# Order of the VectorE work list in a software-pipelined attention + FFN kernel with shared PSUM banks

A Trainium2 kernel in raw Bass, reviewed for correctness before it was run.

## The reference

~~~python
import numpy as np
import jax
import jax.numpy as jnp
def _softmax(x, axis=-1):
    return jax.nn.softmax(x, axis=axis)
def _gelu(x):
    return jax.nn.gelu(x, approximate=True)
def _silu(x):
    return jax.nn.silu(x)
def _sigmoid(x):
    return jax.nn.sigmoid(x)
def _layernorm(x, axis=-1, eps=1e-05):
    m = jnp.mean(x, axis=axis, keepdims=True)
    v = jnp.var(x, axis=axis, keepdims=True)
    return (x - m) / jnp.sqrt(v + eps)
def _scatter_add(tgt, idx, src, axis=0):
    return tgt.at[idx].add(src)
def _segment_sum(src, seg, n):
    return jax.ops.segment_sum(src, seg, n)
kernel_name = 'mk_seq_postln_d1_jaxref_r2_ef2616'
def setup_inputs(seed: int=0):
    np.random.seed(seed)
    _w = jnp.asarray
    def _L0_attn_setup():
        import jax, jax.numpy as jnp
        import numpy as np
        B, N, D = (4, 2048, 512)
        H, M = (16, 128)
        DH = D // H
        def _feature_map(t, omega):
            t_omega = jnp.einsum('bhnd,dm->bhnm', t, omega)
            norm_sq = 0.5 * jnp.sum(t * t, axis=-1, keepdims=True)
            return jnp.exp(t_omega - norm_sq)
        key = jax.random.key(seed)
        ks = jax.random.split(key, 6)
        x = jax.random.normal(ks[0], (B, N, D), dtype=jnp.float32)
        Wqkv = jax.random.normal(ks[1], (D, 3 * D), dtype=jnp.float32) * 0.02
        bqkv = jnp.zeros((3 * D,), dtype=jnp.float32)
        Wout = jax.random.normal(ks[2], (D, D), dtype=jnp.float32) * 0.02
        bout = jnp.zeros((D,), dtype=jnp.float32)
        omega = jax.random.normal(ks[3], (DH, M), dtype=jnp.float32)
        return {'x': x, 'Wqkv': Wqkv, 'bqkv': bqkv, 'Wout': Wout, 'bout': bout, 'omega': omega}
    _L0_attn_in = _L0_attn_setup()
    def _L0_ffn_setup():
        import jax, jax.numpy as jnp
        import numpy as np
        R = 64
        key = jax.random.key(seed)
        k1, k2, k3 = jax.random.split(key, 3)
        B, S, D_IN, D_OUT = (8, 2048, 512, 512)
        x = jax.random.normal(k1, (B, S, D_IN), dtype=jnp.float32)
        weight = jax.random.normal(k2, (D_OUT, D_IN), dtype=jnp.float32) * (1.0 / np.sqrt(D_IN))
        disha = jax.random.normal(k3, (R, D_OUT), dtype=jnp.float32) * 0.01
        return {'x': x, 'weight': weight, 'disha': disha}
    _L0_ffn_in = _L0_ffn_setup()
    _d = {'L0_attn_x': _L0_attn_in['x'], 'L0_attn_Wqkv': _L0_attn_in['Wqkv'], 'L0_attn_bqkv': _L0_attn_in['bqkv'], 'L0_attn_Wout': _L0_attn_in['Wout'], 'L0_attn_bout': _L0_attn_in['bout'], 'L0_attn_omega': _L0_attn_in['omega'], 'L0_ffn_weight': _L0_ffn_in['weight'], 'L0_ffn_disha': _L0_ffn_in['disha']}
    _x0 = _d['L0_attn_x']
    _d['L0_attn_x'] = jax.random.normal(jax.random.fold_in(jax.random.key(seed), 1), (8, 2048, 512), dtype=_x0.dtype)
    del _x0
    return _d
def reference(L0_attn_x, L0_attn_Wqkv, L0_attn_bqkv, L0_attn_Wout, L0_attn_bout, L0_attn_omega, L0_ffn_weight, L0_ffn_disha):
    def _L0_attn_ref(x, Wqkv, bqkv, Wout, bout, omega):
        import jax, jax.numpy as jnp
        import numpy as np
        B, N, D = (4, 2048, 512)
        H, M = (16, 128)
        DH = D // H
        def _feature_map(t, omega):
            t_omega = jnp.einsum('bhnd,dm->bhnm', t, omega)
            norm_sq = 0.5 * jnp.sum(t * t, axis=-1, keepdims=True)
            return jnp.exp(t_omega - norm_sq)
        b, n, d = x.shape
        qkv = x @ Wqkv + bqkv
        q, k, v = jnp.split(qkv, 3, axis=-1)
        def to_heads(t):
            return t.reshape(b, n, H, DH).transpose(0, 2, 1, 3)
        q, k, v = (to_heads(q), to_heads(k), to_heads(v))
        q_prime = _feature_map(q, omega)
        k_prime = _feature_map(k, omega)
        k_sum = jnp.sum(k_prime, axis=2)
        denominator = jnp.einsum('bhnm,bhm->bhn', q_prime, k_sum)[..., None]
        k_v = jnp.einsum('bhnm,bhnd->bhmd', k_prime, v)
        numerator = jnp.einsum('bhnm,bhmd->bhnd', q_prime, k_v)
        out = numerator / (denominator + 1e-06)
        out = out.transpose(0, 2, 1, 3).reshape(b, n, d)
        return out @ Wout + bout
    def _L0_ffn_ref(x, weight, disha):
        import jax, jax.numpy as jnp
        import numpy as np
        R = 64
        result = jnp.einsum('bsd,od->bso', x, weight)
        r = disha.shape[0]
        pooled = x.reshape(*x.shape[:-1], x.shape[-1] // r, r).sum(axis=-2)
        return result + pooled @ disha
    x = L0_attn_x
    x = _layernorm(x + _L0_attn_ref(x, L0_attn_Wqkv, L0_attn_bqkv, L0_attn_Wout, L0_attn_bout, L0_attn_omega), axis=-1)
    x = _layernorm(x + _L0_ffn_ref(x, L0_ffn_weight, L0_ffn_disha), axis=-1)
    return x
_drawn_inputs = setup_inputs
def setup_inputs(seed=0):
    import zlib
    import numpy as np
    out = dict(_drawn_inputs(seed))
    spreads = {'L0_attn_bqkv': (0.0, 0.1), 'L0_attn_bout': (0.0, 0.1)}
    factors = {}
    for name, (base, spread) in spreads.items():
        noise = np.random.default_rng([zlib.crc32(name.encode()), seed]).standard_normal(out[name].shape)
        drawn = base * np.exp(spread * noise) if base else spread * noise
        out[name] = jnp.asarray(drawn.astype(out[name].dtype))
    for name, factor in factors.items():
        out[name] = (out[name] * factor).astype(out[name].dtype)
    return out
~~~

## The kernel before

This version deadlocked:

~~~text
DeadlockException: Deadlock detected!
simulate(): machine quiescent with 63 timeline(s) still parked — deadlock:
  core 0 I-12210: parked on SemWait { wait: SyncWait { sync_type: semaphore, id: 106, ant_name: Some("vp_done"), wait_mode: sem_ge_imm, wait_value: Some(1), wait_reg: None }, receive_overhead_ns: 8 }
  core 0 I-12212: parked on DeviceAcquire { device: Engine { engine: Activation, component: WAIT_STAGE }, role: OTHER, parts: DeviceParts { mask: 65535, mode: 0 } }
  core 0 I-12214: parked on DeviceAcquire { device: Engine { engine: Activation, component: WAIT_STAGE }, role: OTHER, parts: DeviceParts { mask: 65535, mode: 0 } }
  core 0 I-12216: parked on DeviceAcquire { device: Engine { engine: Activation, component: WAIT_STAGE }, role: OTHER, parts: DeviceParts { mask: 65535, mode: 0 } }
  core 0 I-12218: parked on DeviceAcquire { device: Engine { engine: Activation, component: WAIT_STAGE }, role: OTHER, parts: DeviceParts { mask: 65535, mode: 0 } }
  core 0 I-1227: parked on DeviceAcquire { device: Engine { engine: PE, component: WAIT_STAGE }, role: OTHER, parts: DeviceParts { mask: 65535, mode: 0 } }
  core 0 I-1227: parked on SemWait { wait: SyncWait { sync_type: semaphore, id: 112, ant_name: Some("k_lo"), wait_mode: sem_ge_imm, wait_value: Some(4), wait_reg: None }, receive_overhead_ns: 29 }
  core 0 I-1228: parked on DeviceAcquire { device: Engine { engine: PE, component: WAIT_STAGE }, role: OTHER, parts: DeviceParts { mask: 65535, mode: 0 } }
[cut]
~~~

~~~python
from contextlib import ExitStack
import concourse.bass as bass
from concourse import mybir
F32 = mybir.dt.float32
F16 = mybir.dt.float16
BF16 = mybir.dt.bfloat16
ALU = mybir.AluOpType
ACT = mybir.ActivationFunctionType
B, N, D = 8, 2048, 512
H, M = 16, 128
DH = D // H
P = 128
CHUNK = 512
CPB = N // CHUNK
TPC = CHUNK // P
KB = D // P
G = D // P
HPG = H // G
HALF = CHUNK // 2
W1 = DH + 1
WS = 16.0
NORM_MIN = -60000.0
STACK = 98
MOVES = 16 * (3 * HPG + 2 * G)
LN_EPS = 1e-5
DEN_EPS = 1e-6
ORDER = """
FF1'. KF7' KV6' FF1' AT2'
KP0. KF8' KV7' KP0 NM6'
QP0. Z1' QP0 NM7' KF9' KV8'
WO2'. KF10' KV9' WO2'
KP1. AT3' QF0 KF11' KV10' KP1 QF1
WO3'. Y2' QF2 KF12' KV11' WO3' YT2' QF3
KP2. QF4 KF13' KV12' KP2 QF5
FF2'. QF6 KF14' KV13' Y3' FF2' YT3'
KP3. QF7 KF15' KV14' Z2' KP3
QP1. KN KV15' KFIN' QP1
FF3'. NM0 FF3' NM1
VP0. AT0 Z3' VP0 NM2
WO0. NM3 WO0 KF0
VP1. AT1 QF8 VP1 QF9 KF1 KV0 Y0
WO1. YT0 QF10 KF2 WO1 QF11 KV1
QP2. QF12 KF3 QP2 QF13 KV2
VP2. QF14 KF4 Y1 KV3 VP2 QF15 YT1
FF0. KF5 KV4 FF0
QP3. NM4 Z0 QP3 XS KF6 KV5
VP3. NM5 VP3 QN
"""
def pieces(text):
    out = []
    for word in text.split():
        kind = word.rstrip(".'0123456789")
        index = int(word[len(kind):].rstrip(".'") or 0)
        halved = kind in ("KP", "VP", "QP", "WO", "FF")
        out.append((kind, index, "first" if word.endswith(".") else "last" if halved else "all",
                    int("'" in word)))
    return out
def later(order, kinds):
    keyed = [(n + kinds.get(p[0], 0) + (0.5 if p[0] in kinds else 0), p) for n, p in enumerate(order)]
    return [p for _, p in sorted(keyed, key=lambda x: x[0])]
PE_ORDER = pieces(ORDER)
ENDED = [p for p in PE_ORDER if p[2] != "first"]
ACT_ORDER = ENDED
DVE_ORDER = later(ENDED, {"KP": 1, "VP": 1, "QP": 1, "KF": 1, "QF": 1, "AT": 1, "YT": 1})
SP_ORDER = pieces("""
NRQ' XT ST1' LX1 STK NRK ST2' LX2 ST3' LX3 STQ ST0 LXN0
""")
A_KINDS = ("KP", "VP", "KN", "KF", "KV", "KFIN", "XS", "XT", "STK", "NRK")
Q_KINDS = ("QP", "QN", "STQ", "NRQ", "LXN")
def build(nc, xt, x, wqkv, bqk, bv, wout, bout, omega, wffn, disha, out):
    ctx = ExitStack()
    with ctx:
        def sb(name, shape, dt):
            return ctx.enter_context(nc.sbuf_tensor(name, shape, dt))
        def ps(name):
            return ctx.enter_context(nc.psum_tensor(name, [P, 512], F32))
        def sem(name):
            return ctx.enter_context(nc.semaphore(name))
        wqkv_hi, wqkv_lo = (sb(f"wqkv_{s}", [P, KB, 3 * D], F16) for s in ("hi", "lo"))
        wout_hi, wout_lo = (sb(f"wout_{s}", [P, KB, D], F16) for s in ("hi", "lo"))
        wffn_hi, wffn_lo = (sb(f"wffn_{s}", [P, KB, D], F16) for s in ("hi", "lo"))
        xt_f = sb("xt_f", [P, KB, CHUNK], F32)
        xt_hi, xt_lo = (sb(f"xt_{s}", [P, CPB, KB, CHUNK], F16) for s in ("hi", "lo"))
        t_hi = {s: sb(f"t_hi_{s}", [P, G, CHUNK], F16) for s in "kq"}
        t_lo = {s: sb(f"t_lo_{s}", [P, G, CHUNK], F16) for s in "kq"}
        half_norm = sb("half_norm", [P, 2, CHUNK], F16)
        stack = {s: sb(f"stack_{s}", [P, HPG, G, CHUNK], F16) for s in "kq"}
        squares = {s: sb(f"squares_{s}", [P, G, CHUNK], F32) for s in "kq"}
        k_feat = sb("k_feat", [P, 2, 512], F32)
        k_feat_lo = sb("k_feat_lo", [P, 2, 512], BF16)
        v_hi = sb("v_hi", [P, TPC, H, W1], F16)
        v_lo = sb("v_lo", [P, TPC, H, DH], F16)
        kv_hi = sb("kv_hi", [P, H, W1], BF16)
        kv_lo = sb("kv_lo", [P, H, W1], BF16)
        q_feat = sb("q_feat", [P, H, HALF], F32)
        q_feat_lo = sb("q_feat_lo", [P, H, HALF], BF16)
        den = sb("den", [P, 2, 8], F32)
        attn = sb("attn", [P, D], F32)
        at_hi, at_lo = (sb(f"at_{s}", [P, KB, P], F16) for s in ("hi", "lo"))
        yt_hi, yt_lo = (sb(f"yt_{s}", [P, 2, KB, P], F16) for s in ("hi", "lo"))
        rows = sb("rows", [P, TPC, D], F32)
        stats = sb("stats", [P, 2, 6], F32)
        mean_var = sb("mean_var", [P, 2, 2, 2], F32)
        rstd = sb("rstd", [P, 2, 2], F32)
        minus_half = sb("minus_half", [P, 1], F32)
        bias_qk = sb("bias_qk", [P, 2 * G], F32)
        bias_qk16 = sb("bias_qk16", [P, 2 * G], F32)
        bias_v16 = sb("bias_v16", [P, D], F32)
        bias_out = sb("bias_out", [P, D], F32)
        omega_f = sb("omega_f", [P, M], F32)
        omega_s = sb("omega_s", [P, M], F16)
        norm_w = sb("norm_w", [P, 32], F32)
        ident = sb("ident", [P, P], F32)
        w_stage = q_feat[:, :, :].rearrange("p h n -> p (h n)").rearrange("p (s n) -> p s n", s=2)
        kv_f = squares["k"][:, :, :].rearrange("p g n -> p (g n)")[:, 0:H * W1].rearrange(
            "p (h w) -> p h w", w=W1)
        k_feat_hi = k_feat[:, :, :].bitcast(BF16)[:, :, 1::2]
        q_feat_hi = q_feat[:, :, :].bitcast(BF16)[:, :, 1::2]
        kv_ps = [ps("kv_ps0"), ps("kv_ps1")]
        bank_a, bank_kf = ps("bank_a"), ps("bank_kf")
        bank_qf, bank_nm = ps("bank_qf"), ps("bank_nm")
        bank_x, bank_y = ps("bank_x"), ps("bank_y")
        def heads(bank):
            return bank[:, 0:8 * W1].rearrange("p (h w) -> p h w", w=W1)
        names = """const_loaded w_ready pool_const dve_const setup kp_done vp_done kn_done kf_done kv_done
            k_hi k_sq k_lo v_hi_done v_lo_done kn_hi kn_lo k_exp kfl kfin fin_a fin_b fin_c k_stacked
            qp_done qn_done qf_done nm_done at_done wo_done yt_done ff_done q_hi q_sq q_lo qn_hi qn_lo
            q_exp qfl q_stacked den_done rec_done normed at_hi_done at_lo_done yt_hi_done yt_lo_done
            xb_done r1_done st1 ag1 var1 rstd1 y_done r2_done st2 ag2 var2 rstd2 z_done
            xt_loaded xt_hi_done xt_lo_done dve_waited sp_waited""".split()
        S = {n: sem(n) for n in names}
        w_loaded = [sem("w_loaded0"), sem("w_loaded1")]
        x_loaded = [sem(f"x_loaded{t}") for t in range(TPC)]
        stored = [sem(f"stored{t}") for t in range(TPC)]
        def wait(eng, name, value):
            if not isinstance(value, int) or value > 0:
                eng.wait_ge(S[name] if isinstance(name, str) else name, value)
        def chunk_of(b, c, kind, back=0):
            first = 0 if kind in A_KINDS else CPB - 1 if kind in Q_KINDS else CPB
            return CPB * b + c - back - first
        def runs(b, c, kind, back=0):
            return not isinstance(b, int) or 0 <= chunk_of(b, c, kind, back) < B * CPB
        def slots(eng, order, step):
            def slot(b, c):
                for kind, i, what, back in order:
                    if runs(b, c, kind, back) and (kind != "KFIN" or (c - back) % CPB == CPB - 1):
                        step(b, c - back, kind, i, what)
            def iteration(b):
                for c in range(CPB):
                    slot(b, c)
            iteration(0)
            iteration(1)
            with eng.Fori(2, B) as b:
                iteration(b)
            iteration(B)
            slot(B, CPB)
        SETUP_JOBS = KB + 2
        block = ctx.enter_context(nc.Block())
        @block.sync
        def _(sp):
            def load_xt(k):
                sp.dma_start(xt_f[:, :, :], xt[k, :, :, :]).then_inc(S["xt_loaded"], 16)
            for kb in range(2):
                sp.dma_start(w_stage[:, kb, 0:3 * D], wqkv[kb * P:(kb + 1) * P, :]).then_inc(w_loaded[kb], 16)
            load_xt(0)
            for r in range(3):
                sp.dma_start(omega_f[DH * r:DH * (r + 1), :], omega).then_inc(S["const_loaded"], 16)
            sp.dma_start(bias_qk[:, :], bqk).then_inc(S["const_loaded"], 16)
            sp.dma_start(bias_v16[:, :], bv.partition_broadcast(P)).then_inc(S["const_loaded"], 16)
            sp.dma_start(bias_out[:, :], bout.partition_broadcast(P)).then_inc(S["const_loaded"], 16)
            for r in range(2):
                sp.dma_start(attn[64 * r:64 * (r + 1), :], disha).then_inc(S["const_loaded"], 16)
            for n in range(2, SETUP_JOBS):
                sp.wait_ge(S["w_ready"], n - 1)
                src = (wqkv[n * P:(n + 1) * P, :] if n < KB else
                       (wout if n == KB else wffn).rearrange("(k p) n -> p k n", p=P))
                dst = w_stage[:, n % 2, 0:3 * D] if n < KB else \
                    w_stage[:, n % 2, :].rearrange("p (k n) -> p k n", k=KB)
                sp.dma_start(dst, src).then_inc(w_loaded[n % 2], 16)
            def carry():
                sp.sem_inc(S["sp_waited"], 1)
            def load_x(b, c, t, n):
                tile = TPC * n + t
                wait(sp, stored[t], 16 * n)
                carry()
                sp.dma_start(rows[:, t, :], x[tile if isinstance(b, int) else sp.snap(tile), :, :]
                             ).then_inc(x_loaded[t], 16)
            def store(b, c, t, n):
                tile = TPC * n + t
                wait(sp, "z_done", tile + 1)
                carry()
                sp.dma_start(out[tile if isinstance(b, int) else sp.snap(tile), :, :], rows[:, t, :]
                             ).then_inc(stored[t], 16)
            def stack_up(s, n, name):
                wait(sp, f"{s}_lo", G * (n + 1))
                carry()
                wait(sp, f"{s}f_done", 16 * n)
                for j in range(HPG):
                    for row, t in enumerate((t_hi[s], t_lo[s], t_hi[s])):
                        sp.dma_start(stack[s][DH * row:DH * (row + 1), j, :, :],
                                     t[DH * j:DH * (j + 1), :, :]).then_inc(S[name], 16)
            def stack_norms(s, n, name):
                wait(sp, f"{s}n_lo", n + 1)
                for g in range(G):
                    for r in range(2):
                        sp.dma_start(stack[s][96 + r:97 + r, :, g, :],
                                     half_norm[32 * g:32 * g + HPG, r, :]).then_inc(S[name], 16)
            def step(b, c, kind, i, what):
                kA, j, jq = 4 * b + c, 4 * b - 4 + c, 4 * b - 3 + c
                if kind == "XT":
                    n = (kA + 1) % (B * CPB)
                    n = n if isinstance(b, int) else sp.snap(n)
                    wait(sp, "xt_lo_done", kA + 1)
                    carry()
                    load_xt(n)
                elif kind == "STK":
                    stack_up("k", kA, "k_stacked")
                elif kind == "NRK":
                    stack_norms("k", kA, "k_stacked")
                elif kind == "STQ":
                    stack_up("q", jq, "q_stacked")
                elif kind == "NRQ":
                    stack_norms("q", jq, "q_stacked")
                elif kind == "LX":
                    load_x(b, c, i, j)
                elif kind == "LXN":
                    load_x(b, c, i, jq)
                elif kind == "ST":
                    store(b, c, i, j)
            slots(sp, SP_ORDER, step)
            for t in range(TPC):
                sp.wait_ge(stored[t], 16 * B * CPB)
            sp.wait_ge(S["xt_loaded"], 16 * (B * CPB + 1))
        @block.tensor
        def _(pe):
            pe.wait_ge(S["setup"], 1)
            pe.wait_ge(S["pool_const"], 2)
            BANK_USERS = (("KP", "VP", "KN"), ("QP", "QN", "AT", "YT"), ("WO", "FF"))
            FREED = {"KP": ("k_lo", 4), "VP": ("v_lo_done", 4), "KN": ("kn_lo", 1), "QP": ("q_lo", 4),
                     "QN": ("qn_lo", 1), "AT": ("at_lo_done", 4), "YT": ("yt_lo_done", 4),
                     "WO": ("r1_done", 4), "FF": ("r2_done", 4)}
            def bank_free(b, c, kind, i):
                users = next(u for u in BANK_USERS if kind in u)
                mine = [p for p in ENDED if p[0] in users]
                at = next(n for n, p in enumerate(mine) if p[:2] == (kind, i))
                slot = c + mine[at][3]
                for before in range(at - 1, at - 1 - 2 * len(mine), -1):
                    k, n, _, back = mine[before % len(mine)]
                    there = slot + before // len(mine)
                    if runs(b, there, k, back):
                        name, per = FREED[k]
                        wait(pe, name, per * chunk_of(b, there, k, back) + n + 1)
                        return
            def twelve(bank, parts, what, done):
                at = [(kb, s, m) for kb in range(KB) for s, m in (("hi", "hi"), ("lo", "hi"), ("hi", "lo"))]
                for n in (range(0, 6) if what == "first" else range(6, 12)):
                    lhs, rhs = parts(*at[n])
                    last = nc.tensor.matmul(bank[:, :], lhs, rhs, start=n == 0, stop=n == 11)
                if what == "last":
                    last.then_inc(S[done], 1)
            w3, xt_p = {"hi": wqkv_hi, "lo": wqkv_lo}, {"hi": xt_hi, "lo": xt_lo}
            at_p, wo_p = {"hi": at_hi, "lo": at_lo}, {"hi": wout_hi, "lo": wout_lo}
            yt_p, wf_p = [{"hi": yt_hi[:, u, :, :], "lo": yt_lo[:, u, :, :]} for u in range(2)], {"hi": wffn_hi, "lo": wffn_lo}
            def norms(done):
                for g in range(G):
                    last = nc.tensor.matmul(bank_x[32 * g:32 * (g + 1), :] if done == "qn_done" else
                                            bank_a[32 * g:32 * (g + 1), :],
                                            norm_w[:, :], squares[done[0]][:, g, :], start=True, stop=True,
                                            skip_group_check=True)
                last.then_inc(S[done], 1)
            def step(b, c, kind, i, what):
                kA, j, jq = 4 * b + c, 4 * b - 4 + c, 4 * b - 3 + c
                if kind == "KP":
                    if what == "first":
                        if i == 0:
                            wait(pe, "xt_lo_done", kA + 1)
                        bank_free(b, c, kind, i)
                    twelve(bank_a, lambda kb, s, m: (w3[s][:, kb, D + P * i:D + P * (i + 1)],
                                                     xt_p[m][:, c % CPB, kb, :]), what, "kp_done")
                elif kind == "VP":
                    if what == "first":
                        bank_free(b, c, kind, i)
                    twelve(bank_a, lambda kb, s, m: (xt_p[s][:, c % CPB, kb, P * i:P * (i + 1)],
                                                     w3[m][:, kb, 2 * D:3 * D]), what, "vp_done")
                elif kind == "KN":
                    wait(pe, "k_sq", G * (kA + 1))
                    bank_free(b, c, kind, i)
                    norms("kn_done")
                elif kind == "KF":
                    t, g = i // G, i % G
                    if i == 0:
                        wait(pe, "k_stacked", MOVES * (kA + 1))
                    wait(pe, "k_exp", 16 * kA + i)
                    for jj in range(HPG):
                        last = nc.tensor.matmul(bank_kf[:, M * jj:M * (jj + 1)],
                                                stack["k"][0:STACK, jj, g, P * t:P * (t + 1)],
                                                omega_s[0:STACK, :], start=True, stop=True)
                    last.then_inc(S["kf_done"], 1)
                elif kind == "KV":
                    t, g = i // G, i % G
                    if g == 0:
                        wait(pe, "v_lo_done", TPC * kA + t + 1)
                    if i == 0 and c == 0:
                        wait(pe, "kfin", b)
                    wait(pe, "kfl", 16 * kA + i + 1)
                    for jj in range(HPG):
                        h = HPG * g + jj
                        o = kv_ps[h // 8]
                        at = W1 * (h % 8)
                        hi = k_feat_hi[:, i % 2, M * jj:M * (jj + 1)]
                        lo = k_feat_lo[:, i % 2, M * jj:M * (jj + 1)]
                        end = c % CPB == CPB - 1 and t == TPC - 1 and h % 8 == 7
                        nc.tensor.matmul(o[:, at:at + W1], hi, v_hi[:, t, h, :],
                                         start=c == 0 and t == 0 and h % 8 == 0, stop=False,
                                         skip_group_check=True)
                        nc.tensor.matmul(o[:, at:at + DH], hi, v_lo[:, t, h, :], start=False, stop=False,
                                         skip_group_check=True)
                        last = nc.tensor.matmul(o[:, at:at + W1], lo, v_hi[:, t, h, :], start=False,
                                                stop=end, skip_group_check=True)
                    last.then_inc(S["kv_done"], 1)
                elif kind == "QP":
                    if what == "first":
                        bank_free(b, c, kind, i)
                    twelve(bank_x, lambda kb, s, m: (w3[s][:, kb, P * i:P * (i + 1)],
                                                     xt_p[m][:, (c + 1) % CPB, kb, :]), what, "qp_done")
                elif kind == "QN":
                    wait(pe, "q_sq", G * (jq + 1))
                    bank_free(b, c, kind, i)
                    norms("qn_done")
                elif kind == "QF":
                    half, pair = i // 8, i % 8
                    if i == 0:
                        wait(pe, "q_stacked", MOVES * (j + 1))
                    wait(pe, "q_exp", 16 * j + i)
                    for e in range(2):
                        hh = 2 * pair + e
                        last = nc.tensor.matmul(bank_qf[:, HALF * e:HALF * (e + 1)], omega_s[0:STACK, :],
                                                stack["q"][0:STACK, hh // G, hh % G,
                                                           HALF * half:HALF * (half + 1)],
                                                start=True, stop=True)
                    last.then_inc(S["qf_done"], 1)
                elif kind == "NM":
                    t, u = i // 2, i % 2
                    wait(pe, "qfl", 16 * j + 8 * (t // 2 + 1))
                    if i == 0:
                        wait(pe, "kfin", b)
                    wait(pe, "normed", 8 * j + i)
                    for hl in range(8):
                        h = 8 * u + hl
                        hh = G * (h % HPG) + h // HPG
                        pos = slice(P * (t % 2), P * (t % 2 + 1))
                        o = bank_nm[:, W1 * hl:W1 * (hl + 1)]
                        nc.tensor.matmul(o, q_feat_hi[:, hh, pos], kv_hi[:, h, :], start=True, stop=False)
                        nc.tensor.matmul(o, q_feat_hi[:, hh, pos], kv_lo[:, h, :], start=False, stop=False)
                        last = nc.tensor.matmul(o, q_feat_lo[:, hh, pos], kv_hi[:, h, :], start=False,
                                                stop=True)
                    last.then_inc(S["nm_done"], 1)
                elif kind in ("AT", "YT"):
                    if kind == "AT":
                        wait(pe, "normed", 8 * j + 2 * i + 2)
                    else:
                        wait(pe, "y_done", TPC * j + i + 1)
                    bank_free(b, c, kind, i)
                    src = attn[:, :] if kind == "AT" else rows[:, i, :]
                    for kb in range(KB):
                        last = nc.tensor.transpose(bank_x[:, P * kb:P * (kb + 1)],
                                                   src[:, P * kb:P * (kb + 1)], ident[:, :])
                    last.then_inc(S["at_done" if kind == "AT" else "yt_done"], 1)
                elif kind in ("WO", "FF"):
                    if what == "first":
                        wait(pe, "at_lo_done" if kind == "WO" else "yt_lo_done", TPC * j + i + 1)
                        bank_free(b, c, kind, i)
                    l, r = (at_p, wo_p) if kind == "WO" else (yt_p[i % 2], wf_p)
                    twelve(bank_y, lambda kb, s, m: (l[s][:, kb, :], r[m][:, kb, :]), what,
                           "wo_done" if kind == "WO" else "ff_done")
            slots(pe, PE_ORDER, step)
        @block.scalar
        def _(act):
            act.wait_ge(S["setup"], 1)
            def project(s, bank, n, i, first_bias):
                wait(act, f"{s}p_done", G * n + i + 1)
                if i == 0:
                    wait(act, f"{s}_stacked", MOVES * n)
                m = first_bias + i
                nc.scalar.activation(t_hi[s][:, i, :], bank[:, :], ACT.Identity,
                                     bias=bias_qk16[:, m:m + 1]).then_inc(S[f"{s}_hi"], 1)
            def square(s, bank, i, first_bias):
                m = first_bias + i
                nc.scalar.activation(squares[s][:, i, :], bank[:, :], ACT.Square,
                                     bias=bias_qk[:, m:m + 1], scale=1.0 / WS).then_inc(S[f"{s}_sq"], 1)
            def step(b, c, kind, i, what):
                kA, j, jq = 4 * b + c, 4 * b - 4 + c, 4 * b - 3 + c
                if kind == "KP":
                    project("k", bank_a, kA, i, G)
                    if i == 0:
                        wait(act, "kn_done", kA)
                        if c == 1:
                            wait(act, "kfin", b)
                    square("k", bank_a, i, G)
                elif kind == "QP":
                    project("q", bank_x, jq, i, 0)
                    if i == 0:
                        wait(act, "qn_done", jq)
                    square("q", bank_x, i, 0)
                elif kind == "VP":
                    wait(act, "vp_done", TPC * kA + i + 1)
                    if i == 0:
                        wait(act, "kv_done", 16 * kA)
                    nc.scalar.activation(v_hi[:, i, :, 0:DH],
                                         bank_a[:, :].rearrange("p (h d) -> p h d", d=DH),
                                         ACT.Copy).then_inc(S["v_hi_done"], 1)
                elif kind == "KF":
                    wait(act, "kf_done", 16 * kA + i + 1)
                    wait(act, "kv_done", 16 * kA + i - 1)
                    nc.scalar.activation(k_feat[:, i % 2, :], bank_kf[:, :], ACT.Exp,
                                         scale=1.0 / WS).then_inc(S["k_exp"], 1)
                elif kind == "QF":
                    wait(act, "qf_done", 16 * j + i + 1)
                    if i % 8 == 0:
                        wait(act, "nm_done", 8 * j + i // 2)
                    pair = i % 8
                    nc.scalar.activation(q_feat[:, 2 * pair:2 * pair + 2, :],
                                         bank_qf[:, :].rearrange("p (e n) -> p e n", e=2), ACT.Exp,
                                         scale=1.0 / WS).then_inc(S["q_exp"], 1)
                elif kind == "AT":
                    wait(act, "at_done", TPC * j + i + 1)
                    wait(act, "wo_done", TPC * j + i)
                    nc.scalar.activation(at_hi[:, :, :], bank_x[:, :].rearrange("p (k n) -> p k n", k=KB),
                                         ACT.Copy).then_inc(S["at_hi_done"], 1)
                elif kind == "YT":
                    wait(act, "yt_done", TPC * j + i + 1)
                    wait(act, "ff_done", TPC * j + i - 1)
                    nc.scalar.activation(yt_hi[:, i % 2, :, :], bank_x[:, :].rearrange("p (k n) -> p k n", k=KB),
                                         ACT.Copy).then_inc(S["yt_hi_done"], 1)
            slots(act, ACT_ORDER, step)
        @block.vector
        def _(dve):
            v = nc.vector
            v.memset(norm_w[:, :], 0.0).then_inc(S["dve_const"], 1)
            v.memset(minus_half[:, :], -0.5).then_inc(S["dve_const"], 1)
            v.memset(v_hi[:, :, :, DH:W1], 1.0).then_inc(S["dve_const"], 1)
            v.memset(omega_s[96:98, :], WS).then_inc(S["dve_const"], 1)
            dve.wait_ge(S["dve_const"], 4)
            for j in range(HPG):
                v.memset(norm_w[DH * j:DH * (j + 1), j:j + 1], -0.5).then_inc(S["dve_const"], 1)
            dve.wait_ge(S["const_loaded"], 16 * 8)
            v.tensor_copy(omega_s[0:96, :], omega_f[0:96, :]).then_inc(S["dve_const"], 1)
            v.tensor_scalar(bias_qk16[:, :], bias_qk[:, :], WS, None, ALU.mult).then_inc(S["dve_const"], 1)
            v.tensor_scalar(bias_v16[:, :], bias_v16[:, :], WS, None, ALU.mult).then_inc(S["dve_const"], 1)
            dve.wait_ge(S["dve_const"], 11)
            v.tensor_tensor(omega_s[64:96, :], omega_f[64:96, :], omega_s[64:96, :],
                            ALU.subtract).then_inc(S["dve_const"], 1)
            def split_x(slot, k):
                wait(dve, "xt_loaded", 16 * (k + 1))
                v.tensor_copy(xt_hi[:, slot, :, :], xt_f[:, :, :]).then_inc(S["xt_hi_done"], 1)
            for n in range(SETUP_JOBS):
                dve.wait_ge(w_loaded[n % 2], 16 * (n // 2 + 1))
                src = w_stage[:, n % 2, 0:3 * D] if n < KB else w_stage[:, n % 2, :]
                if n < KB:
                    hi, lo = wqkv_hi[:, n, :], wqkv_lo[:, n, :]
                else:
                    hi, lo = (w[:, :, :].rearrange("p k n -> p (k n)")
                              for w in ((wout_hi, wout_lo) if n == KB else (wffn_hi, wffn_lo)))
                if n == KB + 1:
                    for kb in range(KB):
                        last = v.tensor_tensor(src[:, D * kb:D * (kb + 1)], src[:, D * kb:D * (kb + 1)],
                                               attn[:, :], ALU.add).then_inc(S["dve_const"], 1)
                    dve.wait_ge(S["dve_const"], 12 + n + KB)
                v.tensor_scalar(hi, src, WS, None, ALU.mult).then_inc(S["dve_const"], 1)
                dve.wait_ge(S["dve_const"], 12 + n + 1 + (KB if n == KB + 1 else 0))
                v.scalar_tensor_tensor(out=lo, in0=src, scalar=WS, in1=hi, op0=ALU.mult,
                                       op1=ALU.subtract).then_inc(S["w_ready"], 1)
            dve.wait_ge(S["w_ready"], SETUP_JOBS)
            split_x(0, 0)
            v.memset(den[:, :, :], 1.0).then_inc(S["setup"], 1)
            def stats_of(src, ln, u, before, value, s_name, a_name, v_name, n):
                dve.wait_ge(before, value)
                v.bn_stats(stats[:, ln, :], src).then_inc(S[s_name], 1)
                dve.wait_ge(S[s_name], n)
                dve.sem_inc(S["dve_waited"], 1)
                v.bn_aggr(mean_var[:, ln, u, :], stats[:, ln, :]).then_inc(S[a_name], 1)
                dve.wait_ge(S[a_name], n)
                v.tensor_scalar(mean_var[:, ln, u, 1:2], mean_var[:, ln, u, 1:2], LN_EPS, None,
                                ALU.add).then_inc(S[v_name], 1)
            def t_low(s, bank, n, i, first_bias):
                wait(dve, f"{s}_sq", G * n + i + 1)
                if i == 0:
                    wait(dve, f"{s}_stacked", MOVES * n)
                m = first_bias + i
                v.scalar_tensor_tensor(out=t_lo[s][:, i, :], in0=bank[:, :], scalar=bias_qk16[:, m:m + 1],
                                       in1=t_hi[s][:, i, :], op0=ALU.add,
                                       op1=ALU.subtract).then_inc(S[f"{s}_lo"], 1)
            def norm_parts(s, bank, n, k_moved, q_moved):
                wait(dve, f"{s}n_done", n + 1)
                wait(dve, "k_stacked", MOVES * k_moved)
                wait(dve, "q_stacked", MOVES * q_moved)
                v.tensor_scalar(half_norm[:, 0, :], bank[:, :], NORM_MIN, None,
                                ALU.max).then_inc(S[f"{s}n_hi"], 1)
                wait(dve, f"{s}n_hi", n + 1)
                v.scalar_tensor_tensor(out=half_norm[:, 1, :], in0=bank[:, :], scalar=NORM_MIN,
                                       in1=half_norm[:, 0, :], op0=ALU.max,
                                       op1=ALU.subtract).then_inc(S[f"{s}n_lo"], 1)
            def step(b, c, kind, i, what):
                kA, j, jq = 4 * b + c, 4 * b - 4 + c, 4 * b - 3 + c
                n = TPC * j + i + 1
                u = i % 2
                if kind == "KP":
                    t_low("k", bank_a, kA, i, G)
                elif kind == "QP":
                    t_low("q", bank_x, jq, i, 0)
                elif kind == "KN":
                    norm_parts("k", bank_a, kA, kA, jq)
                elif kind == "QN":
                    norm_parts("q", bank_x, jq, min(kA + 1, B * CPB) if isinstance(b, int) else kA + 1, jq)
                elif kind == "VP":
                    wait(dve, "v_hi_done", TPC * kA + i + 1)
                    if i == 0:
                        wait(dve, "kv_done", 16 * kA)
                    v.tensor_tensor(v_lo[:, i, :, :], bank_a[:, :].rearrange("p (h d) -> p h d", d=DH),
                                    v_hi[:, i, :, 0:DH], ALU.subtract).then_inc(S["v_lo_done"], 1)
                elif kind == "KF":
                    wait(dve, "k_exp", 16 * kA + i + 1)
                    wait(dve, "kv_done", 16 * kA + i - 1)
                    v.tensor_tensor(k_feat_lo[:, u, :], k_feat[:, u, :], k_feat_hi[:, u, :],
                                    ALU.subtract).then_inc(S["kfl"], 1)
                elif kind == "QF":
                    wait(dve, "q_exp", 16 * j + i + 1)
                    if i % 8 == 0:
                        wait(dve, "nm_done", 8 * j + i // 2)
                    at = slice(2 * (i % 8), 2 * (i % 8) + 2)
                    v.tensor_tensor(q_feat_lo[:, at, :], q_feat[:, at, :], q_feat_hi[:, at, :],
                                    ALU.subtract).then_inc(S["qfl"], 1)
                elif kind == "KFIN":
                    wait(dve, "kv_done", 16 * (kA + 1))
                    wait(dve, "nm_done", 8 * (j + 1))
                    wait(dve, "kn_done", kA + 2 if runs(b, c + 1, "KN") else kA + 1)
                    for uu in range(2):
                        src = heads(kv_ps[uu])
                        dst = kv_f[:, 8 * uu:8 * uu + 8, :]
                        v.tensor_tensor(dst[:, :, 0:DH],
                                        bias_v16[:, 256 * uu:256 * (uu + 1)].rearrange("p (h d) -> p h d", d=DH),
                                        src[:, :, DH:W1].to_broadcast([P, 8, DH]),
                                        ALU.mult).then_inc(S["fin_a"], 1)
                        v.tensor_copy(dst[:, :, DH:W1], src[:, :, DH:W1]).then_inc(S["fin_a"], 1)
                    done = b + c // CPB
                    wait(dve, "fin_a", 4 * done + 4)
                    for uu in range(2):
                        dst = kv_f[:, 8 * uu:8 * uu + 8, 0:DH]
                        v.tensor_tensor(dst, heads(kv_ps[uu])[:, :, 0:DH], dst, ALU.add).then_inc(S["fin_b"], 1)
                    wait(dve, "fin_b", 2 * done + 2)
                    v.tensor_copy(kv_hi[:, :, :], kv_f[:, :, :]).then_inc(S["fin_c"], 1)
                    wait(dve, "fin_c", done + 1)
                    v.tensor_tensor(kv_lo[:, :, :], kv_f[:, :, :], kv_hi[:, :, :],
                                    ALU.subtract).then_inc(S["kfin"], 1)
                elif kind == "NM":
                    t, uu = i // 2, i % 2
                    m = 8 * j + i + 1
                    wait(dve, "nm_done", m)
                    src = heads(bank_nm)
                    v.tensor_scalar(den[:, 0, :], src[:, :, DH:W1].rearrange("p h o -> p (h o)"), DEN_EPS,
                                    None, ALU.add).then_inc(S["den_done"], 1)
                    wait(dve, "den_done", m)
                    v.reciprocal(den[:, 1, :], den[:, 0, :]).then_inc(S["rec_done"], 1)
                    wait(dve, "rec_done", m)
                    if uu == 0:
                        wait(dve, "at_done", TPC * j + t)
                    v.tensor_tensor(attn[:, 256 * uu:256 * (uu + 1)].rearrange("p (h d) -> p h d", d=DH),
                                    src[:, :, 0:DH],
                                    den[:, 1, :].rearrange("p (h o) -> p h o", o=1).to_broadcast([P, 8, DH]),
                                    ALU.mult).then_inc(S["normed"], 1)
                elif kind == "AT":
                    wait(dve, "at_hi_done", n)
                    v.tensor_tensor(at_lo[:, :, :], bank_x[:, :].rearrange("p (k n) -> p k n", k=KB),
                                    at_hi[:, :, :], ALU.subtract).then_inc(S["at_lo_done"], 1)
                elif kind == "YT":
                    wait(dve, "yt_hi_done", n)
                    v.tensor_tensor(yt_lo[:, u, :, :], bank_x[:, :].rearrange("p (k n) -> p k n", k=KB),
                                    yt_hi[:, u, :, :], ALU.subtract).then_inc(S["yt_lo_done"], 1)
                elif kind == "WO":
                    wait(dve, "wo_done", n)
                    wait(dve, "xb_done", n)
                    v.scalar_tensor_tensor(out=rows[:, i, :], in0=bank_y[:, :], scalar=1.0 / WS / WS,
                                           in1=rows[:, i, :], op0=ALU.mult,
                                           op1=ALU.add).then_inc(S["r1_done"], 1)
                    stats_of(rows[:, i, :], 0, u, S["r1_done"], n, "st1", "ag1", "var1", n)
                elif kind == "Y":
                    wait(dve, "rstd1", n)
                    v.tensor_scalar(rows[:, i, :], rows[:, i, :], mean_var[:, 0, u, 0:1], rstd[:, 0, u:u + 1],
                                    ALU.subtract, ALU.mult).then_inc(S["y_done"], 1)
                elif kind == "FF":
                    wait(dve, "ff_done", n)
                    v.scalar_tensor_tensor(out=rows[:, i, :], in0=bank_y[:, :], scalar=1.0 / WS,
                                           in1=rows[:, i, :], op0=ALU.mult,
                                           op1=ALU.add).then_inc(S["r2_done"], 1)
                    stats_of(rows[:, i, :], 1, u, S["r2_done"], n, "st2", "ag2", "var2", n)
                elif kind == "Z":
                    wait(dve, "rstd2", n)
                    v.tensor_scalar(rows[:, i, :], rows[:, i, :], mean_var[:, 1, u, 0:1], rstd[:, 1, u:u + 1],
                                    ALU.subtract, ALU.mult).then_inc(S["z_done"], 1)
                elif kind == "XS":
                    wait(dve, "qp_done", G * (kA - 2))
                    split_x((c + 1) % CPB, kA + 1)
            slots(dve, DVE_ORDER, step)
        @block.gpsimd
        def _(pool):
            nc.gpsimd.memset(ident[:, :], 0.0).then_inc(S["pool_const"], 1)
            pool.wait_ge(S["pool_const"], 1)
            nc.gpsimd.affine_select(out=ident[:, :], in_=ident[:, :], compare_op=ALU.not_equal, fill=1.0,
                                    base=0, pattern=[[-1, P]], channel_multiplier=1
                                    ).then_inc(S["pool_const"], 1)
            pool.wait_ge(S["dve_const"], 4)
            pool.wait_ge(S["const_loaded"], 16 * 8)
            def split_x_low(slot, k):
                wait(pool, "xt_hi_done", k + 1)
                for kb in range(KB):
                    last = nc.gpsimd.tensor_tensor(xt_lo[:, slot, kb, :], xt_f[:, kb, :],
                                                   xt_hi[:, slot, kb, :], ALU.subtract)
                last.then_inc(S["xt_lo_done"], 1)
            def add_bias(j, t):
                wait(pool, x_loaded[t], 16 * (j + 1))
                nc.gpsimd.tensor_tensor(rows[:, t, :], rows[:, t, :], bias_out[:, :],
                                        ALU.add).then_inc(S["xb_done"], 1)
            split_x_low(0, 0)
            BIAS_BEHIND = (("NM", 0), ("NM", 1), ("QF", 12), ("Z", 0))
            def step(b, c, kind, i, what):
                kA, j = 4 * b + c, 4 * b - 4 + c
                if kind in ("WO", "FF"):
                    ln = 0 if kind == "WO" else 1
                    wait(pool, f"var{ln + 1}", TPC * j + i + 1)
                    nc.gpsimd.tensor_tensor(rstd[:, ln, i % 2:i % 2 + 1], mean_var[:, ln, i % 2, 1:2],
                                            minus_half[:, :], ALU.pow).then_inc(S[f"rstd{ln + 1}"], 1)
                elif (kind, i) in BIAS_BEHIND:
                    add_bias(j, BIAS_BEHIND.index((kind, i)))
                elif kind == "XS":
                    split_x_low((c + 1) % CPB, kA + 1)
            slots(pool, ENDED, step)
_OUT_SHAPE = (B, N, D)
def kernel(**inputs):
    import numpy as _np
    import concourse.bacc as _bacc
    from concourse.bass_utils import run_bass_kernel_spmd as _run
    x = _np.ascontiguousarray(inputs["L0_attn_x"])
    n_chunks, n_tiles = B * N // CHUNK, B * N // P
    bqkv = _np.ascontiguousarray(inputs["L0_attn_bqkv"])
    arrays = {
        "xt": _np.ascontiguousarray(x.reshape(n_chunks, CHUNK, KB, P).transpose(0, 3, 2, 1)),
        "x": x.reshape(n_tiles, P, D),
        "wqkv": _np.ascontiguousarray(inputs["L0_attn_Wqkv"]),
        "bqk": _np.ascontiguousarray(bqkv[:2 * D].reshape(2 * G, P).T),
        "bv": _np.ascontiguousarray(bqkv[2 * D:]),
        "wout": _np.ascontiguousarray(inputs["L0_attn_Wout"]),
        "bout": _np.ascontiguousarray(inputs["L0_attn_bout"]),
        "omega": _np.ascontiguousarray(inputs["L0_attn_omega"]),
        "wffn": _np.ascontiguousarray(_np.asarray(inputs["L0_ffn_weight"]).T),
        "disha": _np.ascontiguousarray(inputs["L0_ffn_disha"]),
    }
    nc = _bacc.Bacc("TRN2", target_bir_lowering=False, num_devices=1)
    args = [nc.dram_tensor(n, a.shape, mybir.dt.from_np(a.dtype), kind="ExternalInput").ap()
            for n, a in arrays.items()]
    out = nc.dram_tensor("out", (n_tiles, P, D), F32, kind="ExternalOutput").ap()
    build(nc, *args, out)
    r = _run(nc, [arrays], core_ids=[0])
    return r.results[0]["out"].reshape(_OUT_SHAPE)
~~~

## The change

Each compute engine walks a static per-slot work list derived from `ORDER`. VectorE runs a copy in which selected kinds are moved later, so that it does not stall on ScalarE or TensorE results that are still being produced. The previous version deadlocked in the first slot. This version adds `KN`, the split of the key norms, to the kinds that move, so that the order on VectorE again matches the order in which `bank_a` changes hands.

~~~diff
--- before.py
+++ after.py
@@ -60,9 +60,9 @@
     return [p for _, p in sorted(keyed, key=lambda x: x[0])]
 PE_ORDER = pieces(ORDER)
 ENDED = [p for p in PE_ORDER if p[2] != "first"]
 ACT_ORDER = ENDED
-DVE_ORDER = later(ENDED, {"KP": 1, "VP": 1, "QP": 1, "KF": 1, "QF": 1, "AT": 1, "YT": 1})
+DVE_ORDER = later(ENDED, {"KP": 1, "VP": 1, "QP": 1, "KF": 1, "QF": 1, "AT": 1, "YT": 1, "KN": 1})
 SP_ORDER = pieces("""
 NRQ' XT ST1' LX1 STK NRK ST2' LX2 ST3' LX3 STQ ST0 LXN0
 """)
 A_KINDS = ("KP", "VP", "KN", "KF", "KV", "KFIN", "XS", "XT", "STK", "NRK")
~~~

## The check

The check is the build for the chip, then a run in the instruction-level simulator with its race detector on. The run must end, and the outputs must be finite and agree with the reference within bounds. The ways it can end:

A. it passes
B. a data race: two accesses to the same memory (SBUF, PSUM or DRAM) that nothing orders, a PSUM bank conflict among them
C. a semaphore race: a wait that different increments can meet, or an increment or clear that is not ordered with a wait and can change what the wait sees
D. deadlock or hang: instructions wait on each other for ever, whether the build finds the cycle, the simulator stops, or the run times out
E. NaN or inf turns up in an output or on the way
F. wrong values: finite, but they differ from the reference by more than the check allows
G. a read of memory that was never written or still holds another tile's data, or an access out of bounds
H. the build refuses the kernel: no space, an operand or instruction that the hardware rules do not allow, or a check of the builder such as low-precision accumulation
I. the chip stops the program with an error

## The review, before the run

**The old cycle.** In `ENDED`, KP3 has index 44, KN 45, KV15' 46, KFIN' 47 and QP1 48. `later` gives a moved kind the key n+1.5, so KP3 sorted at 45.5 while KN stayed at 45. VectorE then waited on `kn_done` before producing the fourth `k_lo`. TensorE's KN waits for `k_lo` ≥ 4 through `bank_free`, which is the parked wait in the report. KN now sorts at 46.5, giving KP3 (45.5), KN (46.5), KFIN' (47), NM0 (49), QP1 (49.5). The cycle is gone.

**New position against its consumers.**
- VP0 on TensorE needs `kn_lo`; VectorE runs KN before anything that depends on VP0.
- KFIN' waits on `kn_done`, `kv_done` and `nm_done`, all TensorE counts. KV15' needs `kfl` from KF15' (42.5), which is earlier.
- NM0 on TensorE needs `kfin`. QP1's last half and FF3' need nothing later than YT3' (40.5) and FF2' (38).
- AT0 needs `normed` from NM1 (51) and `q_lo` from QP1 (49.5).

**Other inversions in the list.** `bank_x` runs AT2', QP0, AT3', YT2', YT3', QP1, AT0, AT1, YT0, QP2, YT1, QP3, QN. The VectorE keys are 4.5, 10.5, 17.5, 28.5, 40.5, 49.5, 53.5, 60.5, 67.5, 75.5, 84.5, 90.5, 95, which is monotone. `bank_y` kinds are not moved. In `bank_a`, VP3 (95.5) follows QN (95) on VectorE, but TensorE's QN needs only `q_sq` and `q_lo`.

**half_norm, shared by keys and queries.** This place deserves the least trust.
- KN waits for `k_stacked` ≥ 320·kA and `q_stacked` ≥ 320·jq. MOVES = 16·(12+8) = 320 matches 12 + 8 DMAs. NRQ' is first in the SP slot and needs only the previous slot's `qn_lo`.
- QN waits for `k_stacked` ≥ 320·(kA+1), so this slot's NRK must finish. The SP entries before it need Z1', KP3, KF15' and KN, all earlier on their engines.
- In slots 32–34 KN does not run; `min(kA + 1, B * CPB)` caps the count at 32 chunks.
- STK and STQ wait on `kf_done` and `qf_done`. Those imply that the previous 320 was reached, so new increments cannot stand in for old ones.

**squares["k"] / kv_f alias.** KFIN writes after `kn_done` ≥ 4b+1, and ScalarE rewrites after `kfin` ≥ b at c == 1. At slot 32 the wait falls back to 32. KFIN runs at slots 4, 8, …, 32, so `kfin` reaches 8, as NM0 there needs.

**PSUM.** Every bank goes from ScalarE to VectorE to TensorE by semaphore: `k_sq` before `t_low`, `k_lo` before the next writer. KN writes all 128 partitions, four times 32, so VectorE's full read is initialised. The PSUM page of the Trainium skill says a start clears the whole bank in the quadrants written. KV therefore starts only at h % 8 == 0, and KN's four starts hit separate quadrants.

**Reused buffers.**
- `xt_hi`/`xt_lo` wait on `qp_done` ≥ 4(kA−2), the last reader of chunk kA−3.
- `k_feat` waits for KV(i−2).
- `q_feat` waits for the four NMs of the other half.
- `attn` waits on `at_done`; `rows` waits on `stored[t]`.

**Prologue and tail.** Slots 0–2 run only key/value work, and negative waits are skipped. Queries start at slot 3. NM, WO and FF start at slot 4 and finish at slot 36. `xt_loaded` ends at 33·16 and `stored[t]` at 32·16, as the last waits ask.

**Pool.** `add_bias` sits behind NM0, NM1, QF12 and Z0. Its loads (LXN0, then LX1–3) depend only on earlier Z work, so `rstd` is never held back.

**Numerics.** The WS factors cancel: 1/16 in the exps, 1/256 after WO, 1/16 after FF. Key and value bias, disha tiling, the epsilons and the fp16/bf16 hi/lo splits agree with the reference. The change touches no operand shape or memory size, and the earlier version already reached the simulator.

The remaining risk is that everything past the first key projections had not run in the version before.

A 0.79, B 0.06, C 0.02, D 0.06, E 0.01, F 0.03, G 0.01, H 0.01, I 0.01

Forecast: A.

## The result

The version passed the check.

## Why

**The changed list.** In `ENDED` (counted from 0) KP3 is piece 44, KN 45, KFIN' 47 and AT0 52. A moved kind gets key n + 1.5.

In the earlier version KN kept key 45 and KP3 had 45.5, so VectorE came to KN first. It stopped at `wait(dve, f"{s}n_done", n + 1)`, which is `kn_done` ≥ 1 in the first slot. The fourth `k_lo` increment belongs to KP3, which stood behind that wait.

TensorE holds the opposite order, KP3 then KN. KN's `bank_free` asks for 4·0 + 3 + 1 = 4 of `k_lo`. That is the parked PE wait on `k_lo` with value 4. ScalarE's parked wait on `vp_done` 1 is VP0, which comes later on TensorE. The cut report prints no VectorE line, so the VectorE half is read from the code.

With `"KN": 1`, KN sorts at 46.5, behind KP3 at 45.5, and the cycle is gone. The two versions differ only in this entry; one stopped and the other passed, so the entry decides the deadlock.

**How much room the position has.**
- A `"KP": 3` would put KP3 at 47.5, behind KN, and restore the cycle in the first slot (not run).
- A `"KN": 9` would put KN at 54.5, behind AT0 at 53.5. On TensorE the first half of VP0 waits for `kn_lo` and stands before AT0, while VectorE's AT0 would wait for that transpose before reaching KN. AT0 first runs in slot 4, so slots 0 to 3 would not show it (not run).

**`half_norm`.** KN writes it, NRK copies it out, QN overwrites it and NRQ' copies it out. `norm_parts` waits for `MOVES * k_moved` and `MOVES * q_moved`. MOVES = 16·(12 + 8) = 320 counts both the stack moves and the norm moves. VectorE's QF0 and KF0 add a second chain through TensorE's waits on `q_stacked` and `k_stacked`. Had MOVES left out the 8 norm moves, TensorE's KF0 could read rows 96 and 97 of `stack` before they land (not run).

**`squares["k"]` and `kv_f`.** KFIN' waits for `kn_done` of `kA + 2` where its slot has a KN. At slots 4b from 4 to 28 this is 4b + 1, so that slot's KN has read the squares; VectorE's own KN, now directly ahead of KFIN', waits for the same count. At slot 32, which has no KN, the wait is `kA + 1` = 32. ScalarE writes the area again only after `wait(act, "kfin", b)` at c == 1.

**`bank_a`, `bank_x`, `bank_y`.** `bank_free` waits on VectorE's last read of the previous user. VectorE's keys for the `bank_x` users rise from AT2' (4.5) to QN (95) in TensorE's order. XS (90) precedes QP3 (90.5) on VectorE and waits for QP3's `qp_done`, but QP3's own wait on TensorE is for YT1's `yt_lo_done` (84.5), and NM4, which stands between its halves there, waits for QF15 (83.5) and NM3 (56), all ahead of XS on VectorE.

**`kv_ps`.** Only `h % 8 == 0` with t == 0 and c == 0 sets `start`, so a later head's start cannot clear another head's accumulation.

**Not settled.** The pass shows that the whole run ends and that the detector accepts its order. It does not show which waits are needed, since several are doubled, nor how far the outputs lie inside the bounds.

## On a chip

No chip run is shown, so DMA and engine timing on hardware stay open. The Trainium skill's page "ScalarE: Activation LUTs" reports measured `exp` errors of up to 165 ULP; nothing shown says by how much they move the outputs.

## The review in hindsight

The forecast was right. The deciding step was computing the sort keys, "KP3 (45.5), KN (46.5), KFIN' (47)", matching the old order to the parked `k_lo` wait, and then checking the users of `bank_x`, and VP3 of `bank_a`, for the same inversion.

Four points were loose. The review said that "Every bank goes from ScalarE to VectorE to TensorE by semaphore", but `bank_kf` and `bank_qf` are read by ScalarE alone, and `bank_nm`, `bank_y`, `kv_ps` and the norms of KN and QN by VectorE alone; TensorE waits for those readers too, so the conclusion stands. The review said of the Pool loads that they "depend only on earlier Z work". On the SP queue LX2 and LX3 also stand behind STK and NRK, which wait for `k_lo`, `kf_done` and `kn_lo`. Those come early enough in the slot, so the conclusion holds, but KN's new position is part of that chain.

The list of inversions left out XS ahead of QP3 on VectorE, where XS waits for QP3's own `qp_done`.

`half_norm` was named as the least trusted place without noting that VectorE's QF0 and KF0 already order its reuse a second time. The room on either side of KN's new key, which is what the change really touches, would have been a better place to doubt.

## What to carry to other kernels

When one engine's static work list is derived by shifting some kinds, compute the sorted keys and compare them with the other engines' order for every shared bank, including kinds that were not shifted. A consumer left in place can overtake a shifted producer that it depends on, as KN overtook KP3 here. Check the shifted piece from both sides: behind what it needs, and ahead of everything whose producer waits for it, in each slot where those pieces run.
